# A change to a kernel

A Trainium2 kernel in Tile for eight cores. Each change is traced through the code before it is run; then its result is given, and at the end why.

## The inputs

From the reference program:

~~~python
kernel_name = 'mk_conv_preact_d2_conv_nchw256_0dce19'
~~~

The reference program's inputs, by name, type and shape, before any split over the cores:

~~~text
x: bfloat16 [16, 256, 64, 64]
L0_conv_W_qkv: bfloat16 [384, 256]
L0_conv_W_out: bfloat16 [256, 128]
L0_conv_b_out: bfloat16 [256]
L0_conv_g_norm: bfloat16 [256]
L0_conv_g_out: bfloat16 [256]
L1_conv_w_qkv: bfloat16 [768, 256]
L1_conv_w_dw: bfloat16 [768, 1, 5, 5]
L1_conv_w_pw: bfloat16 [96, 8, 8]
L1_conv_w_proj: bfloat16 [256, 512]
L1_conv_bn_gamma: bfloat16 [256]
L1_conv_bn_beta: bfloat16 [256]
L1_conv_bn_mean: bfloat16 [256]
L1_conv_bn_var: bfloat16 [256]
~~~

## The kernel

This version passes the check below.

~~~python
import contextlib
import ml_dtypes
import numpy as np
import concourse.bass as bass
import concourse.tile as tile
from concourse import mybir
from concourse.libnrt import ArmIdentity
from concourse.kernels.custom_comms.operand import get_peer_info
DT = mybir.dt
BF = DT.bfloat16
F32 = DT.float32
AF = mybir.ActivationFunctionType
ALU = mybir.AluOpType
AX = mybir.AxisListType
POOL = mybir.EngineType.Pool
CORES = ("core_a", "core_b", "hbm")
GROUPS = [list(range(8))]
NIMG = 2
OUT_CHUNKS = 4
OUT_PX = 4096 // OUT_CHUNKS
STAGE = 546
FIRST_STORES = 8
FIRST_SENDS = 4
def input_shard_spec():
    return {
        "x": (CORES, None, None, None),
        "L1_conv_w_dw": (CORES, None, None, None),
        "L1_conv_w_pw": (CORES, None, None),
    }
def _tap_selection():
    s = np.zeros((100, 2, 24, 32), np.float32)
    for half in range(2):
        for q in range(24):
            r, yo, xo = q // 8, (q % 8) // 4, q % 4
            for ys in range(2):
                for xs in range(4):
                    ky, kx = 2 * r + ys - yo, 4 * half + xs - xo
                    if 0 <= ky < 5 and 0 <= kx < 5:
                        for c in range(4):
                            s[c * 25 + ky * 5 + kx, half, q, c * 8 + ys * 4 + xs] = 1.0
    return s
def _block_mask(n):
    i = np.arange(128) // n
    return (i[:, None] == i[None, :]).astype(np.float32)
class Kernel:
    def __init__(self, tc, ins, outs):
        self.tc, self.nc, self.ins, self.out = tc, tc.nc, ins, outs[0]
        self.flip = 0
    def act(self, out, in_, func=AF.Copy, **kw):
        return self.nc.scalar.activation(out, in_, func, **kw)
    def evict_biased(self, out, in_, bias):
        self.flip ^= 1
        if self.flip:
            self.act(out, in_, AF.Identity, bias=bias)
        else:
            self.nc.vector.tensor_scalar(out, in_, bias, None, ALU.add)
    def transpose(self, out, in_):
        k = in_.shape[0]
        self.nc.tensor.transpose(out, in_, self.ident[0:k, 0:k])
    def column(self, pool, name, n):
        nc = self.nc
        t = pool.tile([128, n], BF, name=f"{name}_b")
        nc.sync.dma_start(out=t[:], in_=self.ins[name][:].rearrange("(b p) -> p b", p=128))
        f = self.const.tile([128, n], F32, name=f"{name}_f")
        nc.vector.tensor_copy(f[:], t[:])
        return f
    def table(self, name, array, dtype=BF, pool=None, queue=None):
        nc = self.nc
        array = array.astype(ml_dtypes.bfloat16 if dtype == BF else np.float32)
        t = (pool or self.const).tile(list(array.shape), dtype, name=name)
        (queue or nc.scalar).dma_start(out=t[:], in_=nc.inline_tensor(array, name=name + "_src")[:, :])
        return t
    def constants(self):
        nc, const = self.nc, self.const
        self.ident = self.table("ident", np.eye(128))
        self.mean8 = self.table("mean8", _block_mask(8) / 8.0, F32)
        self.ones = const.tile([128, 128], BF, name="ones")
        nc.vector.memset(self.ones[:], 1.0)
        self.eps = const.tile([128, 3], F32, name="eps")
        for i, e in enumerate((1e-5, 1e-12, 1e-15)):
            nc.vector.memset(self.eps[:, i : i + 1], e)
    def late_constants(self):
        self.mask32 = self.table("mask32", _block_mask(32) * 32.0**-0.5, F32, queue=self.nc.sync)
        self.mask8 = self.table("mask8", _block_mask(8), F32, queue=self.nc.sync)
        xs = np.arange(128) % 4
        self.edge = self.table("edge", np.stack([xs >= 2, xs < 2], 1), F32, queue=self.nc.sync)
        head = np.arange(128) // 8
        pick = head[:, None] == np.arange(32)[None, :]
        self.pick = self.table("pick", pick, F32, queue=self.nc.sync)
        self.spread = self.table("spread", np.tile(pick.T, (4, 1)), queue=self.nc.sync)
    def rsqrt(self, out, in_, eps_col, tmp):
        self.act(tmp, in_, AF.Ln, bias=self.eps[:, eps_col : eps_col + 1])
        self.act(out, tmp, AF.Exp, scale=-0.5)
    def conv_weights(self, setup):
        nc, tc, ins = self.nc, self.tc, self.ins
        dw = setup.tile([12, 200], BF, name="dw")
        nc.scalar.dma_start(out=dw[:], in_=ins["L1_conv_w_dw"][:, :, :, :].rearrange("(g c) u a b -> g (c u a b)", g=12))
        pw = setup.tile([96, 8], BF, name="pw")
        nc.scalar.dma_start(out=pw[:], in_=ins["L1_conv_w_pw"][:, :, :].rearrange("g o c -> (g o) c"))
        rep = self.table("rep", np.tile(np.repeat(np.eye(8), 8, 1), (1, 2)), pool=setup)
        sel = self.table("sel", _tap_selection().reshape(100, 1536), pool=setup)
        sel = sel[:].rearrange("k (a b c) -> k a b c", a=2, b=24)
        dwT = setup.tile([100, 2, 12], BF, name="dwT")
        for hf in range(2):
            pt = self.ps_a.tile([128, 1024], BF, name="psa")
            self.transpose(pt[0:100, 0:12], dw[:, 100 * hf : 100 * hf + 100])
            nc.vector.tensor_copy(dwT[:, hf, :], pt[0:100, 0:12])
        pwT = setup.tile([8, 96], BF, name="pwT")
        pt = self.ps_a.tile([128, 1024], BF, name="psa")
        self.transpose(pt[0:8, 0:96], pw[:])
        nc.vector.tensor_copy(pwT[:], pt[0:8, 0:96])
        pr = self.ps_b.tile([128, 512], F32, name="psb")
        nc.tensor.matmul(pr[:, 0:96], rep[:], pwT[:], start=True, stop=True)
        pwr = setup.tile([128, 12, 8], BF, name="pwr")
        nc.vector.tensor_copy(pwr[:], pr[:, 0:96].rearrange("p (g o) -> p g o", g=12))
        ps = self.ps_a.tile([128, 512], F32, name="psa")
        taps = dwT[:].rearrange("k f (h t) -> k f t h", t=3)
        for q in range(24):
            for half in range(2):
                for hf in range(2):
                    row = 64 * half + 32 * hf
                    nc.tensor.matmul(
                        ps[row : row + 32, 12 * q : 12 * q + 12],
                        sel[:, half, q, :],
                        taps[:, hf],
                        start=True,
                        stop=True,
                        tile_position=(0, row),
                    )
        band = setup.tile([128, 3, 4, 24], BF, name="band")
        for t in range(3):
            nc.vector.tensor_copy(band[:, t], ps[:, 0:288].rearrange("p (q t h) -> p t h q", t=3, h=4)[:, t])
        wl = setup.tile([128, 3, 4, 192], BF, name="wl")
        pwv = pwr[:].rearrange("p (h t) o -> p t h o", t=3)
        for t in range(3):
            for h in range(4):
                if t:
                    o = wl[:, t, h].rearrange("p (q o) -> p q o", o=8)
                    i0 = band[:, t, h].unsqueeze(2).to_broadcast([128, 24, 8])
                    i1 = pwv[:, t, h].unsqueeze(1).to_broadcast([128, 24, 8])
                else:
                    o = wl[:, t, h].rearrange("p (r o x) -> p r o x", r=3, o=8)
                    i0 = band[:, t, h].rearrange("p (r x) -> p r x", r=3).unsqueeze(2).to_broadcast([128, 3, 8, 8])
                    i1 = pwv[:, t, h].unsqueeze(1).unsqueeze(3).to_broadcast([128, 3, 8, 8])
                nc.vector.tensor_tensor(o, i0, i1, ALU.mult)
        wp = setup.tile([128, 6, 2, 192], BF, name="wpair")
        for half in range(2):
            for e in range(2):
                nc.sync.dma_start(
                    out=wp[64 * e : 64 * e + 64, :, half, :],
                    in_=wl[64 * half : 64 * half + 64].rearrange("p t (g e) f -> p (t g) e f", e=2)[:, :, e],
                )
        self.wd = self.dram.tile([128, 8, 2304], BF, name="wd")
        gather = contextlib.ExitStack()
        cc = gather.enter_context(tc.collective(replica_groups=GROUPS, shared_outs=[self.wd[:]], sems=1))
        inc = cc.remote_dma_broadcast_einops(
            self.wd[:], wp[:].rearrange("p a b f -> p (a b f)"), remote_sem=cc.sems[0], repeat="R p f -> S p R f"
        )
        def finish():
            cc.wait_inc(cc.sems[0], inc, acquire=[self.wd[:]])
            gather.close()
        return finish
    def weights0(self, setup):
        nc, ins, const, V = self.nc, self.ins, self.const, self.nc.vector
        self.w0 = const.tile([128, 2, 384], BF, name="w0")
        nat = setup.tile([128, 3, 256], BF, name="nat0")
        nc.sync.dma_start(out=nat[:], in_=ins["L0_conv_W_qkv"][:, :].rearrange("(b p) c -> p b c", p=128))
        g_norm = self.column(setup, "L0_conv_g_norm", 2)
        gn16 = const.tile([128, 2], F32, name="gn16")
        V.tensor_scalar(gn16[:], g_norm[:], 16.0, None, ALU.mult)
        for cb in range(2):
            pt = self.ps_a.tile([128, 1024], BF, name="psa")
            for b in range(3):
                self.transpose(pt[:, 128 * b : 128 * b + 128], nat[:, b, 128 * cb : 128 * cb + 128])
            V.tensor_scalar(self.w0[:, cb, :], pt[:, 0:384], gn16[:, cb : cb + 1], None, ALU.mult)
        g_out = self.column(setup, "L0_conv_g_out", 2)
        b_out = self.column(setup, "L0_conv_b_out", 2)
        self.g16 = const.tile([128, 2], F32, name="g16")
        V.tensor_scalar(self.g16[:], g_out[:], 16.0, None, ALU.mult)
        self.b_out = b_out
        self.bg = const.tile([128, 2], F32, name="bg")
        V.tensor_tensor(self.bg[:], b_out[:], self.g16[:], ALU.mult)
        self.wo = const.tile([128, 256], BF, name="wo")
        nat = setup.tile([128, 2, 128], BF, name="nat1")
        nc.sync.dma_start(out=nat[:], in_=ins["L0_conv_W_out"][:, :].rearrange("(b p) c -> p b c", p=128))
        pt = self.ps_a.tile([128, 1024], BF, name="psa")
        for b in range(2):
            self.transpose(pt[:, 128 * b : 128 * b + 128], nat[:, b, :])
        V.tensor_copy(self.wo[:], pt[:, 0:256])
    def weights1(self, setup):
        nc, ins, const, V = self.nc, self.ins, self.const, self.nc.vector
        gamma = self.column(setup, "L1_conv_bn_gamma", 2)
        beta = self.column(setup, "L1_conv_bn_beta", 2)
        mean = self.column(setup, "L1_conv_bn_mean", 2)
        var = self.column(setup, "L1_conv_bn_var", 2)
        tmp = const.tile([128, 2], F32, name="bntmp")
        inv = const.tile([128, 2], F32, name="bninv")
        self.rsqrt(inv[:], var[:], 0, tmp[:])
        V.tensor_tensor(inv[:], inv[:], gamma[:], ALU.mult)
        self.bnb = const.tile([128, 2], F32, name="bnb")
        V.tensor_tensor(tmp[:], mean[:], inv[:], ALU.mult)
        V.tensor_tensor(self.bnb[:], beta[:], tmp[:], ALU.subtract)
        self.w1 = const.tile([128, 2, 3, 2, 128], BF, name="w1")
        nat = setup.tile([128, 6, 256], BF, name="nat2")
        nc.sync.dma_start(out=nat[:], in_=ins["L1_conv_w_qkv"][:, :].rearrange("(b p) c -> p b c", p=128))
        for cb in range(2):
            pt = self.ps_a.tile([128, 1024], BF, name="psa")
            for b in range(6):
                self.transpose(pt[:, 128 * b : 128 * b + 128], nat[:, b, 128 * cb : 128 * cb + 128])
            src = pt[:, 0:768].rearrange("p (u h t d) -> p t u h d", u=2, t=3, d=8)
            for t in range(3):
                V.tensor_copy(self.w1[:, cb, t, :, :].rearrange("p u (h d) -> p u h d", d=8), src[:, t])
        self.wp = const.tile([128, 4, 256], BF, name="wp")
        nat = setup.tile([128, 2, 512], BF, name="nat3")
        nc.sync.dma_start(out=nat[:], in_=ins["L1_conv_w_proj"][:, :].rearrange("(b p) c -> p b c", p=128))
        for ob in range(2):
            V.tensor_scalar(nat[:, ob, :], nat[:, ob, :], inv[:, ob : ob + 1], None, ALU.mult)
        pt = self.ps_a.tile([128, 1024], BF, name="psa")
        for blk in range(4):
            for ob in range(2):
                o = 256 * blk + 128 * ob
                self.transpose(pt[:, o : o + 128], nat[:, ob, 128 * blk : 128 * blk + 128])
        V.tensor_copy(self.wp[:].rearrange("p a b -> p (a b)"), pt[:])
    def follow(self, one, behind):
        order = mybir.DependencyInfo(mybir.DependencyClass.NoSync, mybir.DependencyReason.DATA)
        self.tc.add_manual_dep(one.ins, behind.ins.name, order, reason="order on one queue")
    def group_norm(self, src, ring, spare=None, behind=None):
        nc, V = self.nc, self.nc.vector
        st = self.small.tile([128, 2, 8, 6], F32, name="bnst" + ring)
        mv = self.small.tile([128, 2, 2], F32, name="bnmv" + ring)
        sq = self.small.tile([128, 2], F32, name="gnsq" + ring)
        for cb in range(2):
            first = 4 if cb and spare is not None else 0
            for c in range(first, 8):
                one = V.bn_stats(st[:, cb, c, :], src[:, cb, 512 * c : 512 * c + 512])
                if behind is not None:
                    self.follow(one, behind)
            V.bn_aggr(mv[:, cb, :], st[:, cb, first:, :])
        V.tensor_tensor(sq[:], mv[:, :, 0], mv[:, :, 0], ALU.mult)
        V.tensor_tensor(mv[:, :, 1], mv[:, :, 1], sq[:], ALU.add)
        if spare is not None:
            sums = self.small.tile([128, 2], F32, name="gnsums")
            xh = src[:, 1, 0:2048]
            self.act(spare[:, 0:2048], xh, AF.Copy, scale=1.0 / 2048, accum_out=sums[:, 0:1])
            self.act(spare[:, 2048:4096], xh, AF.Square, scale=2048.0**-0.5, accum_out=sums[:, 1:2])
            V.tensor_tensor(sums[:], sums[:], mv[:, 1, :], ALU.add)
            V.tensor_scalar(mv[:, 1, :], sums[:], 0.5, None, ALU.mult)
        ps = (self.ps_b if ring == "psb" else self.ps_a).tile([128, 512], F32, name=ring)
        nc.tensor.matmul(ps[:, 0:4], self.mean8[:], mv[:].rearrange("p a b -> p (a b)"), start=True, stop=True)
        g = self.small.tile([128, 2, 2], F32, name="gng" + ring)
        V.tensor_copy(g[:].rearrange("p a b -> p (a b)"), ps[:, 0:4])
        V.tensor_tensor(sq[:], g[:, :, 0], g[:, :, 0], ALU.mult)
        V.tensor_tensor(sq[:], g[:, :, 1], sq[:], ALU.subtract)
        V.tensor_scalar(sq[:], sq[:], 0.0, None, ALU.max)
        rstd = self.small.tile([128, 2], F32, name="gnrstd" + ring)
        nb = self.small.tile([128, 2], F32, name="gnnb" + ring)
        tmp = self.small.tile([128, 2], F32, name="gntmp" + ring)
        self.rsqrt(rstd[:], sq[:], 0, tmp[:])
        V.tensor_tensor(nb[:], g[:, :, 0], rstd[:], ALU.mult)
        V.tensor_scalar(nb[:], nb[:], -1.0, None, ALU.mult)
        return rstd, nb
    def load(self, img, X):
        nc = self.nc
        xin = self.ins["x"][img].rearrange("(cb p) h w -> p cb (h w)", p=128)
        for cb in range(2):
            for k in range(2):
                nc.sync.dma_start(out=X[:, cb, 2048 * k : 2048 * k + 2048], in_=xin[:, cb, 2048 * k : 2048 * k + 2048])
    def sum_squares(self, ps, t0, sq):
        for k in range(4):
            for cb in range(2):
                self.nc.tensor.matmul(
                    ps[:, t0 + k : t0 + k + 1],
                    sq[:, cb, 128 * k : 128 * k + 128],
                    self.ones[:, 0:1],
                    start=cb == 0,
                    stop=cb == 1,
                )
    def wide(self, ring, dtype=F32):
        pool = {"psa": self.ps_a, "psb": self.ps_b, "psq": self.ps_q}[ring]
        return pool.tile([128, 512 if dtype == F32 else 1024], dtype, name=ring)
    def layer0_norm(self, img, X):
        self.qT = self.l0.tile([128, 4096], BF, name="qT")
        rstd, nb = self.group_norm(X, "psb", self.qT[:] if img == 0 else None, self.kmaxed if img else None)
        for k in range(4):
            for cb in range(2):
                xc = X[:, cb, 1024 * k : 1024 * k + 1024]
                self.nc.vector.tensor_scalar(xc, xc, rstd[:, cb : cb + 1], nb[:, cb : cb + 1], ALU.mult, ALU.add)
    def layer0(self, img, X):
        nc, V, T = self.nc, self.nc.vector, self.nc.tensor
        xin = self.ins["x"][img].rearrange("(cb p) h w -> p cb (h w)", p=128)
        qT = self.qT
        r_kv, r_q, r_t = ("psb", "psq", "psb") if img else ("psa", "psb", "psq")
        if img == 0:
            V.tensor_copy(self.next_x[:].rearrange("p c (k x) -> p c k x", k=2)[:, :, :, 0], X[:, :, 4094:4096])
        ssq = self.ps_q.tile([128, 512], F32, name="psq")
        lnq = self.small.tile([128, 32], F32, name="lnq")
        iv = self.small.tile([128, 32], F32, name="ivq", bufs=2)
        for c in range(8):
            xc = X[:, :, 512 * c : 512 * c + 512]
            sq = self.l0.tile([128, 2, 512], BF, name="sq", bufs=2)
            self.act(sq[:, 0], xc[:, 0], AF.Square)
            (nc.gpsimd if img else V).tensor_tensor(sq[:, 1], xc[:, 1], xc[:, 1], ALU.mult)
            self.sum_squares(ssq, 4 * c, sq)
            if c % 4 == 3:
                h = slice(16 * (c // 4), 16 * (c // 4) + 16)
                self.rsqrt(iv[:, h], ssq[:, h], 1, lnq[:, h])
        KV = self.l0.tile([128, 32, 258], BF, name="KV")
        V.memset(KV[:, :, 256:258], 1.0)
        K = KV[:, :, 0:128]
        mt = self.l0.tile([128, 8, 128], BF, name="kmax")
        for t4 in range(8):
            psq = self.wide(r_q)
            for pr in range(2):
                ps = self.wide(r_kv)
                for k in range(2):
                    t = 4 * t4 + 2 * pr + k
                    xt = X[:, :, 128 * t : 128 * t + 128]
                    kq = 2 * pr + k
                    for cb in range(2):
                        T.matmul(psq[:, 128 * kq : 128 * kq + 128], xt[:, cb], self.w0[:, cb, 0:128], start=cb == 0, stop=cb == 1)
                        T.matmul(ps[:, 256 * k : 256 * k + 256], xt[:, cb], self.w0[:, cb, 128:384], start=cb == 0, stop=cb == 1)
                    self.act(KV[:, t, 0:256], ps[:, 256 * k : 256 * k + 256], scale=iv[:, t : t + 1])
            qv = psq[:].rearrange("p (a d) -> p a d", d=32)
            mx = self.small.tile([128, 16], F32, name="qmx", bufs=2)
            V.tensor_reduce(mx[:], qv, AX.X, ALU.max)
            qs = self.l0.tile([128, 512], F32, name="qs", bufs=2)[:].rearrange("p (a b) -> p a b", b=32)
            V.tensor_tensor(qs, qv, mx[:].unsqueeze(2).to_broadcast([128, 16, 32]), ALU.subtract)
            eq = self.l0.tile([128, 512], BF, name="eq", bufs=2)[:].rearrange("p (a b) -> p a b", b=32)
            for k in range(4):
                t = 4 * t4 + k
                self.act(
                    eq[:, 4 * k : 4 * k + 4].rearrange("p a b -> p (a b)"),
                    qs[:, 4 * k : 4 * k + 4].rearrange("p a b -> p (a b)"),
                    AF.Exp,
                    scale=iv[:, t : t + 1],
                )
            sm = self.small.tile([128, 16], F32, name="qsum", bufs=2)
            V.tensor_reduce(sm[:], eq, AX.X, ALU.add)
            rs = self.small.tile([128, 16], F32, name="qrec", bufs=2)
            V.reciprocal(rs[:], sm[:])
            normalise = V if img == 0 and t4 < 3 else nc.gpsimd
            normalise.tensor_tensor(eq, eq, rs[:].unsqueeze(2).to_broadcast([128, 16, 32]), ALU.mult)
            pt = self.wide(r_t, BF)
            for k in range(4):
                self.transpose(pt[:, 128 * k : 128 * k + 128], eq[:, 4 * k : 4 * k + 4, :].rearrange("p a b -> p (a b)"))
            V.tensor_copy(qT[:, 512 * t4 : 512 * t4 + 512], pt[:, 0:512])
            if t4 == 3:
                V.tensor_tensor(mt[:], K[:, 0:8], K[:, 8:16], ALU.max)
            elif t4 > 3 and t4 % 2:
                V.tensor_tensor(mt[:], mt[:], K[:, 4 * t4 - 4 : 4 * t4 + 4], ALU.max)
        w = 4
        while w >= 1:
            V.tensor_tensor(mt[:, 0:w], mt[:, 0:w], mt[:, w : 2 * w], ALU.max)
            w //= 2
        pt = self.ps_b.tile([128, 1024], BF, name="psb")
        self.transpose(pt[:, 0:128], mt[:, 0, :])
        km = self.small.tile([128, 1], F32, name="km")
        self.kmaxed = V.tensor_reduce(km[:], pt[:, 0:128], AX.X, ALU.max)
        dg = self.small.tile([128, 128], BF, name="kdiag")
        V.tensor_scalar(dg[:], self.ident[:], km[:, 0:1], None, ALU.mult)
        ps = self.ps_b.tile([128, 512], F32, name="psb")
        T.matmul(ps[:, 0:128], self.ones[:], dg[:], start=True, stop=True)
        mb = self.small.tile([128, 128], BF, name="kmb")
        V.tensor_copy(mb[:], ps[:, 0:128])
        ctx = self.ps_q.tile([128, 512], F32, name="psq")
        for part in range(4):
            Kp = K[:, 8 * part : 8 * part + 8]
            V.tensor_tensor(Kp, Kp, mb[:].unsqueeze(1).to_broadcast([128, 8, 128]), ALU.subtract)
            self.act(Kp, Kp, AF.Exp)
            for t in range(8 * part, 8 * part + 8):
                T.matmul(ctx[:, 0:129], KV[:, t, 0:128], KV[:, t, 128:257], start=t == 0, stop=t == 31)
        rd = self.small.tile([128, 1], F32, name="krec")
        V.reciprocal(rd[:], ctx[:, 128:129])
        cn = self.small.tile([128, 128], BF, name="ctxn")
        V.scalar_tensor_tensor(cn[:], ctx[:, 0:128], rd[:, 0:1], self.mask32[:], ALU.mult, ALU.mult)
        pt = self.ps_b.tile([128, 1024], BF, name="psb")
        self.transpose(pt[:, 0:128], cn[:])
        ct = self.small.tile([128, 128], BF, name="ctxT")
        V.tensor_copy(ct[:], pt[:, 0:128])
        ps = self.ps_b.tile([128, 512], F32, name="psb")
        T.matmul(ps[:, 0:256], ct[:], self.wo[:], start=True, stop=True)
        Mt = self.small.tile([128, 256], BF, name="Mt")
        V.tensor_copy(Mt[:], ps[:, 0:256])
        for c in range(8):
            sl = slice(512 * c, 512 * c + 512)
            xr = self.l0.tile([128, 2, 512], BF, name="xr", bufs=2)
            nc.sync.dma_start(out=xr[:], in_=xin[:, :, sl])
            og = self.l0.tile([128, 2, 512], BF, name="og", bufs=2)
            s2 = self.l0.tile([128, 2, 512], BF, name="sq", bufs=2)
            for ob in range(2):
                ps = self.wide(r_kv)
                T.matmul(ps[:], Mt[:, 128 * ob : 128 * ob + 128], qT[:, sl], start=True, stop=True)
                self.act(s2[:, ob, :], ps[:], AF.Square, bias=self.b_out[:, ob : ob + 1])
                if ob and img == 0:
                    self.act(og[:, ob, :], ps[:], AF.Identity, scale=self.g16[:, ob : ob + 1], bias=self.bg[:, ob : ob + 1])
                else:
                    V.tensor_scalar(og[:, ob, :], ps[:], self.g16[:, ob : ob + 1], self.bg[:, ob : ob + 1], ALU.mult, ALU.add)
            ssq = self.ps_q.tile([128, 512], F32, name="psq")
            self.sum_squares(ssq, 0, s2)
            ln = self.small.tile([128, 4], F32, name="lno", bufs=2)
            iv = self.small.tile([128, 4], BF, name="ivo", bufs=2)
            self.rsqrt(iv[:], ssq[:, 0:4], 1, ln[:])
            ps = self.ps_b.tile([128, 512], F32, name="psb")
            for k in range(4):
                T.matmul(
                    ps[:, 128 * k : 128 * k + 128],
                    iv[:, k : k + 1].to_broadcast([128, 128]),
                    self.ident[:],
                    start=True,
                    stop=True,
                )
            ivb = self.l0.tile([128, 512], BF, name="eq", bufs=2)
            self.act(ivb[:], ps[:])
            for ob in range(2):
                (nc.gpsimd if ob and img == 0 else V).tensor_tensor(og[:, ob, :], og[:, ob, :], ivb[:], ALU.mult)
                (V, nc.gpsimd)[ob].tensor_tensor(X[:, ob, sl], og[:, ob, :], xr[:, ob, :], ALU.add)
    def layer0_second(self):
        self.layer0_norm(1, self.next_x)
        self.layer0(1, self.next_x)
    def kv_weights(self, blk, Tk, Tv):
        nc, V, T = self.nc, self.nc.vector, self.nc.tensor
        acc = self.ps_a.tile([128, 512], F32, name="psa")
        for i in range(32):
            T.matmul(acc[:, 0:129], Tk[:, i, :], Tv[:, i, 0:129], start=i == 0, stop=i == 31)
        kv = self.small.tile([128, 128], BF, name="kvB")
        V.tensor_tensor(kv[:], acc[:, 0:128], self.mask8[:], ALU.mult)
        ks = self.small.tile([128, 1], F32, name="ksum")
        V.tensor_copy(ks[:], acc[:, 128:129])
        D = self.small.tile([128, 32], BF, name=f"D{blk}")
        V.tensor_scalar(D[:], self.pick[:], ks[:, 0:1], None, ALU.mult)
        pt = self.ps_a.tile([128, 1024], BF, name="psa")
        self.transpose(pt[:, 0:128], kv[:])
        kt = self.small.tile([128, 128], BF, name="kvT")
        V.tensor_copy(kt[:], pt[:, 0:128])
        ps = self.ps_a.tile([128, 512], F32, name="psa")
        T.matmul(ps[:, 0:256], kt[:], self.wp[:, blk, :], start=True, stop=True)
        Fw = self.small.tile([128, 256], BF, name=f"F{blk}")
        V.tensor_copy(Fw[:], ps[:, 0:256])
        self.D[blk], self.F[blk] = D, Fw
    def bank(self):
        if self.img:
            return self.ps_b.tile([128, 512], F32, name="psb")
        return self.ps_a.tile([128, 512], F32, name="psa")
    def reciprocals(self, blk, half):
        T = self.nc.tensor
        q = self.Q[blk]
        ps = self.bank()
        for j in range(4):
            px = 2048 * half + 512 * j
            T.matmul(
                ps[32 * j : 32 * j + 32, :], self.D[blk][:], q[:, px : px + 512], start=True, stop=True, tile_position=(0, 32 * j)
            )
        self.act(ps[:], ps[:], AF.Ln, bias=self.eps[:, 2:3])
        r = self.l1.tile([128, 512], BF, name="r1", bufs=2)
        self.act(r[:], ps[:], AF.Exp, scale=-1.0)
        return blk, half, r
    def scale_q(self, blk, half, r):
        V, T = self.nc.vector, self.nc.tensor
        q = self.Q[blk]
        for j in range(4):
            px = 2048 * half + 512 * j
            pr = self.bank()
            T.matmul(
                pr[:], self.spread[32 * j : 32 * j + 32, :], r[32 * j : 32 * j + 32, :], start=True, stop=True, tile_position=(32 * j, 0)
            )
            V.tensor_tensor(q[:, px : px + 512], q[:, px : px + 512], pr[:], ALU.mult)
    def project(self, X, t, u):
        nc, T = self.nc, self.nc.tensor
        st = self.st[self.st_turn]
        self.st_turn ^= 1
        xv = X[:].rearrange("p cb (i y j x) -> p cb y x i j", i=32, y=2, j=16, x=4)
        for y in range(2):
            for x in range(4):
                ps = self.ps_a.tile([128, 512], F32, name="psa")
                for cb in range(2):
                    T.matmul(ps[:], self.w1n[:, cb, t, u, :], xv[:, cb, y, x], start=cb == 0, stop=cb == 1)
                ph, base = self.phase(y, x)
                self.evict_biased(st[:, ph, base : base + 512], ps[:], self.qkvb[:, 2 * t + u : 2 * t + u + 1])
        return st
    def phase(self, y, x):
        return 4 * y + (x + 2) % 4, 17 if x >= 2 else 16
    def pixel_major(self, st, dst, relu):
        for y in range(2):
            for xp in range(2):
                pt = self.ps_a.tile([128, 1024], BF, name="psa")
                for k in range(8):
                    ph, base = self.phase(y, 2 * xp + k // 4)
                    lo = base + 128 * (k % 4)
                    self.transpose(pt[:, 128 * k : 128 * k + 128], st[:, ph, lo : lo + 128])
                n = 8 * (2 * y + xp)
                src = pt[:].rearrange("p (a b) -> p a b", a=8)
                if relu:
                    self.nc.vector.tensor_scalar(dst[:, n : n + 8, 0:128], src, 0.0, None, ALU.max)
                else:
                    self.nc.vector.tensor_copy(dst[:, n : n + 8, 0:128], src)
    def windows(self, st, t, u, part):
        nc = self.nc
        W = self.l1.tile([128, 1536], BF, name="W", bufs=3)
        r0 = 4 * u + 2 * part
        nc.sync.dma_start(
            out=W[:].rearrange("p (r f) -> p r f", r=2), in_=self.wd[:, r0 : r0 + 2, 768 * t : 768 * t + 768]
        )
        G = self.l1.tile([128, 2, 4, STAGE], BF, name="G", bufs=3)
        for k in range(4):
            src = st[64 * part + 16 * k : 64 * part + 16 * k + 16]
            self.last_dma = nc.sync.dma_start(out=G[:, 0, k, :], in_=src)
        nc.gpsimd.tensor_copy(G[:, 1, :, 0:544], G[:, 0, :, 1:545])
        for half in range(2):
            edge = G[:, half, :, 0:544].rearrange("p k (i j) -> p k i j", j=16)[:, :, :, 15 * half]
            self.act(edge, edge, scale=self.edge[:, half : half + 1])
        self.send_first()
        self.drip()
        return G, W
    def conv(self, unit, t, part, dst):
        nc, T = self.nc, self.nc.tensor
        steps = [(half, r) for half in range(2) for r in range(3)]
        G, W = unit
        W = W[:].rearrange("p (g b r f) -> p g b r f", g=4, b=2, r=3)
        for pair in range(2):
            ps = [self.ps_a.tile([128, 512], F32, name="psa") for _ in range(2)]
            if t == 0:
                for n, (half, r) in enumerate(steps):
                    for pl in range(2):
                        for e in range(2):
                            rows = slice(64 * e, 64 * e + 64)
                            T.matmul(
                                ps[e][64 * pl : 64 * pl + 64, :],
                                W[rows, 2 * pair + pl, half, r, :],
                                G[rows, half, 2 * pair + pl, 16 * r : 16 * r + 512],
                                start=n == 0,
                                stop=n == 5,
                                tile_position=(64 * e, 64 * pl),
                            )
                qs = self.l1.tile([128, 2, 512], BF, name="qagg", bufs=2)
                for e in range(2):
                    self.act(qs[:, e, :], ps[e][:], AF.Relu)
                    for pl in range(2):
                        h = 8 * part + 2 * (2 * pair + pl) + e
                        nc.gpsimd.dma_start(
                            out=dst[8 * h : 8 * h + 8, :].rearrange("o (x f) -> o x f", x=8), in_=qs[64 * pl : 64 * pl + 64, e, :]
                        )
                continue
            for m in range(2):
                for k in range(4):
                    for n, (half, r) in enumerate(steps):
                        lo = 16 * (8 * (2 * pair + m) + r)
                        for e in range(2):
                            rows = slice(64 * e, 64 * e + 64)
                            T.matmul(
                                ps[e][:].rearrange("p (m x g o) -> p m x g o", m=2, x=8, g=4)[:, m, :, k, :],
                                G[rows, half, k, lo : lo + 128],
                                W[rows, k, half, r, :],
                                start=n == 0,
                                stop=n == 5,
                                tile_position=(64 * e, 0),
                            )
            for e in range(2):
                o = dst[:, 16 * pair : 16 * pair + 16, 64 * part : 64 * part + 64]
                o = o.rearrange("p x (g e o) -> p x g e o", g=4, e=2)[:, :, :, e, :]
                self.act(o, ps[e][:].rearrange("p (x g o) -> p x g o", x=16, g=4), AF.Relu if t == 1 else AF.Copy)
    def prepare(self, X):
        nc, V, T = self.nc, self.nc.vector, self.nc.tensor
        rstd, nb = self.group_norm(X, "psa")
        nbb = self.small.tile([128, 2], BF, name="nbb")
        V.tensor_copy(nbb[:], nb[:])
        self.w1n = self.l1.tile([128, 2, 3, 2, 128], BF, name="w1n", bufs=2)
        for cb in range(2):
            V.tensor_scalar(self.w1n[:, cb], self.w1[:, cb], rstd[:, cb : cb + 1], None, ALU.mult)
        ps = self.ps_a.tile([128, 512], F32, name="psa")
        for b in range(6):
            for cb in range(2):
                T.matmul(ps[:, b : b + 1], self.w1[:, cb, b // 2, b % 2, :], nbb[:, cb : cb + 1], start=cb == 0, stop=cb == 1)
        self.qkvb = self.small.tile([128, 6], F32, name="qkvb", bufs=2)
        V.tensor_copy(self.qkvb[:], ps[:, 0:6])
    def raw_q(self, st, u):
        for y in range(2):
            for x in range(4):
                ph, base = self.phase(y, x)
                o = self.Q[u][:, 512 * (4 * y + x) : 512 * (4 * y + x) + 512]
                self.nc.vector.tensor_scalar(o, st[:, ph, base : base + 512], 0.0, None, ALU.max)
    def attention(self, xs, second):
        Tk, Tv = self.pm
        self.img = 0
        self.prepare(xs[0])
        stq = self.project(xs[0], 0, 0)
        q0 = self.windows(stq, 0, 0, 0)
        for img in range(NIMG):
            X = xs[img]
            self.img = img
            self.Q = [self.lq.tile([128, 4096], BF, name=f"Q{b}") for b in range(4)]
            self.D, self.F = {}, {}
            for u in range(2):
                q1 = self.windows(stq, 0, u, 1)
                self.raw_q(stq, u)
                r0 = self.reciprocals(2, 0) if u else None
                stk = self.project(X, 1, u)
                k0 = self.windows(stk, 1, u, 0)
                r1 = self.reciprocals(2, 1) if u else None
                self.pixel_major(stk, Tk, True)
                if u:
                    self.scale_q(*r0)
                self.conv(q0, 0, 0, self.Q[2 + u])
                k1 = self.windows(stk, 1, u, 1)
                if img and u:
                    self.await_first(1)
                    self.pending += self.first_stores(1, xs[0][:])
                if u:
                    self.scale_q(*r1)
                stv = self.project(X, 2, u)
                self.pixel_major(stv, Tv, False)
                self.kv_weights(u, Tk, Tv)
                self.conv(q1, 0, 1, self.Q[2 + u])
                v0 = self.windows(stv, 2, u, 0)
                r0 = self.reciprocals(u, 0)
                self.conv(k0, 1, 0, Tk)
                v1 = self.windows(stv, 2, u, 1)
                if img and u == 0:
                    self.await_first(0)
                    self.pending = list(self.first_stores(0, xs[0][:]))
                self.scale_q(*r0)
                r1 = self.reciprocals(u, 1)
                self.conv(k1, 1, 1, Tk)
                self.scale_q(*r1)
                if u == 0:
                    stq = self.project(X, 0, 1)
                    q0 = self.windows(stq, 0, 1, 0)
                self.conv(v0, 2, 0, Tv)
                self.conv(v1, 2, 1, Tv)
                self.kv_weights(2 + u, Tk, Tv)
                if u == 0 and img == 0:
                    second()
            last = [self.reciprocals(3, half) for half in range(2)]
            if img == 0:
                self.prepare(xs[1])
                stq = self.project(xs[1], 0, 0)
                q0 = self.windows(stq, 0, 0, 0)
            for one in last:
                self.scale_q(*one)
            if img == 0:
                self.project_out(0, X, X[:].rearrange("p o (c x) -> p o c x", c=OUT_CHUNKS))
                self.sends = list(range(2 * FIRST_SENDS))
        for one in self.pending:
            self.store(*one, behind=self.last_dma)
        self.pending = []
    def project_out(self, img, X, y):
        nc, V, T = self.nc, self.nc.vector, self.nc.tensor
        for c in range(OUT_CHUNKS):
            for s in range(OUT_PX // 512):
                for ob in range(2):
                    ps = self.ps_a.tile([128, 512], F32, name="psa")
                    for pr in range(4):
                        i = (c * OUT_PX + s * 512) // 128 + pr
                        for blk in range(4):
                            Q = self.Q[blk][:]
                            rhs = Q.rearrange("p (y x i j) -> p i y j x", y=2, x=4, i=32)[:, i]
                            T.matmul(
                                ps[:, 128 * pr : 128 * pr + 128],
                                self.F[blk][:, 128 * ob : 128 * ob + 128],
                                rhs,
                                start=blk == 0,
                                stop=blk == 3,
                            )
                    px = c * OUT_PX + s * 512
                    V.scalar_tensor_tensor(
                        y[:, ob, c, s * 512 : s * 512 + 512], ps[:], self.bnb[:, ob : ob + 1], X[:, ob, px : px + 512], ALU.add, ALU.add
                    )
            if img:
                self.deliver(c, self.rx[c], y[:, :, c], True, own=c == 0)
                px = slice(c * OUT_PX, (c + 1) * OUT_PX)
                for ob in range(2):
                    self.store(self.out_view(1, ob)[0][:, px], y[:, ob, c])
                    self.store(self.out_view(1, ob)[1:8][:, :, px].rearrange("r p x -> p r x"), self.rx[c][:, :, ob, :])
    def deliver(self, n, to_tile, y, wait, own=False):
        tc, cc = self.tc, self.cc
        for arm in tc.SwitchCoreId([POOL], n=128):
            rank = arm.logical % 8
            base = arm.logical - rank
            if rank:
                to = get_peer_info(arm.pa, self.pa[base])
                cc.remote_dma(
                    to_tile[:, rank - 1] if wait else to_tile[rank - 1],
                    y,
                    remote_sem=cc.sems[n],
                    pid=to.peer_pid,
                    routing_id=to.peer_routing_id,
                    dma_engine_mask=to.peer_dma_mask,
                )
            else:
                if own:
                    to = get_peer_info(arm.pa, arm.pa)
                    own = cc.sems[-1]
                    cc.remote_dma(
                        self.own[:],
                        self.ones[:, 0:16],
                        remote_sem=own,
                        pid=to.peer_pid,
                        routing_id=to.peer_routing_id,
                        dma_engine_mask=to.peer_dma_mask,
                    )
                    cc.wait_inc(own, bin(to.peer_dma_mask).count("1"), acquire=[self.own[:]])
                if wait:
                    self.arrive(arm, n, to_tile[:])
    def arrive(self, arm, n, to_tile, sends=1):
        base = arm.logical - arm.logical % 8
        total = sum(bin(get_peer_info(self.pa[base + r], arm.pa).peer_dma_mask).count("1") for r in range(1, 8))
        self.cc.wait_inc(self.cc.sems[n], sends * total, acquire=[to_tile])
    def send_first(self, n=1):
        X = self.first
        for _ in range(min(n, len(self.sends))):
            k = self.sends.pop(0)
            ob, n = divmod(k, FIRST_SENDS)
            piece = slice(n * 4096 // FIRST_SENDS, (n + 1) * 4096 // FIRST_SENDS)
            self.deliver(ob, self.rd[:, :, ob, piece], X[:, ob, piece], False, own=k == 0)
    def await_first(self, ob):
        for arm in self.tc.SwitchCoreId([POOL], n=128):
            if arm.logical % 8 == 0:
                self.arrive(arm, ob, self.rd[:, :, ob], FIRST_SENDS)
    def out_view(self, img, ob):
        return self.out[:, :, :, :].rearrange("(r m) (o p) h w -> m o r p (h w)", m=NIMG, o=2)[img, ob]
    def store(self, out, in_, behind=None):
        one = self.nc.sync.dma_start(out=out, in_=in_, cond=self.is0)
        if behind is not None:
            self.follow(one, behind)
    def first_stores(self, ob, y):
        n = 4096 // FIRST_STORES
        yield self.out_view(0, ob)[0], y[:, ob]
        for c in range(FIRST_STORES):
            px = slice(n * c, n * c + n)
            yield self.out_view(0, ob)[1:8][:, :, px], self.rd[:, :, ob, px]
    def drip(self):
        for _ in range(min(3, len(self.pending))):
            self.store(*self.pending.pop(0), behind=self.last_dma)
    def run(self):
        tc, nc = self.tc, self.nc
        pid = nc.sync.partition_id()
        self.is0 = pid == 0
        self.pa = {ArmIdentity(k, n=128).logical: ArmIdentity(k, n=128).pa for k in range(128)}
        with (
            nc.allow_low_precision(reason="bf16 activations"),
            tc.tile_pool(name="dram", bufs=1, space=bass.MemoryType.DRAM) as self.dram,
            tc.sbuf_pool(name="const", bufs=1) as self.const,
            tc.sbuf_pool(name="small", bufs=1) as self.small,
            tc.sbuf_pool(name="xbuf", bufs=1) as xbuf,
            tc.sbuf_pool(name="lq", bufs=1) as self.lq,
            tc.psum_pool(name="ps_a", bufs=5) as self.ps_a,
            tc.psum_pool(name="ps_b", bufs=2) as self.ps_b,
            tc.psum_pool(name="ps_q", bufs=1) as self.ps_q,
        ):
            self.rd = self.dram.tile([7, 128, 2, 4096], BF, name="rd")
            self.own = self.dram.tile([128, 16], BF, name="own")
            xs = [xbuf.tile([128, 2, 4096], BF, name=f"X{i}") for i in range(NIMG)]
            self.load(0, xs[0])
            nc.scalar.preload_act_table_set("natural_log_exp_and_others")
            self.constants()
            with tc.sbuf_pool(name="l0", bufs=1) as self.l0:
                with tc.sbuf_pool(name="setup", bufs=1) as setup:
                    self.next_x = xs[1]
                    self.layer0_norm(0, xs[0])
                    gathered = self.conv_weights(setup)
                    self.weights0(setup)
                    self.late_constants()
                    self.layer0(0, xs[0])
                    self.load(1, xs[1])
                    self.weights1(setup)
                    gathered()
                with (
                    tc.sbuf_pool(name="l1", bufs=1, reuse_waits="tile") as self.l1,
                    tc.collective(replica_groups=GROUPS, shared_outs=[self.rd[:], self.own[:]], sems=3, alternate_barrier_sems=True) as self.cc,
                ):
                    self.st = [self.l1.tile([128, 8, STAGE], BF, name=f"st{i}") for i in range(2)]
                    self.st_turn = 0
                    self.pm = (self.l1.tile([128, 32, 128], BF, name="Tk"), self.l1.tile([128, 32, 130], BF, name="Tv"))
                    for s in self.st:
                        nc.vector.memset(s[:, :, 0:17], 0.0)
                        nc.vector.memset(s[:, :, 528:STAGE], 0.0)
                    nc.gpsimd.memset(self.pm[1][:, :, 128:130], 1.0)
                    self.pending, self.sends, self.first = [], [], xs[0]
                    self.attention(xs, self.layer0_second)
            with tc.sbuf_pool(name="receive", bufs=1, reuse_waits="tile") as receive:
                self.rx = [receive.tile([128, 7, 2, OUT_PX], BF, name=f"rx{c}") for c in range(OUT_CHUNKS)]
                with tc.collective(
                    replica_groups=GROUPS,
                    shared_outs=[r[:] for r in self.rx] + [self.own[:]],
                    sems=OUT_CHUNKS + 1,
                    alternate_barrier_sems=True,
                ) as self.cc:
                    y = xs[0][:].rearrange("p a b -> p (a b)").rearrange("p (c o x) -> p o c x", c=OUT_CHUNKS, o=2)
                    self.project_out(1, xs[1], y)
def kernel(tc, ins, outs):
    Kernel(tc, ins, outs).run()
~~~

## The check

Each version is built for the chip and then run in the instruction-level simulator with its race detector on. The run must end, and the outputs must be finite and agree with the reference within bounds. A version can fail by a data race, a semaphore race, a deadlock, NaN or inf, wrong values, a read of memory that it has not written, or a refusal by the build. The simulator fills memory that was never written with NaN and refuses most reads of bytes that still belong to an earlier tile. Tile gives a tile its slot at its first write; tiles of one tag take their slots in the order in which the code first writes them, while other ready work may be reordered; a deadlock over slots is found when the kernel is built. The race detector takes semaphore waits and drains, with what follows from them, as order. Queue order serves between TensorE's matmuls and transposes, except in the row-tile case below; on another engine it does not order a compute instruction's write after an earlier compute instruction's read, whatever the distance. It also counts as data races, when nothing orders them, two engines on one PSUM bank and 32-partition quadrant, reads included; two matmuls from different row tiles of one tiling mode into one bank and quadrant; and two Pool instructions in which different Q7 cores both read or both write the same 16 partitions, the cores being counted from each operand's start partition. A wait on an engine's compute instruction covers its earlier compute instructions. Most reads of SBUF or PSUM bytes last written under another tensor's name are refused, padding included.

## Change 1, to the kernel above

~~~diff
--- before.py
+++ after.py
@@ -504,17 +504,28 @@
         for k in range(4):
             src = st[64 * part + 16 * k : 64 * part + 16 * k + 16]
             self.last_dma = nc.sync.dma_start(out=G[:, 0, k, :], in_=src)
-        nc.gpsimd.tensor_copy(G[:, 1, :, 0:544], G[:, 0, :, 1:545])
-        for half in range(2):
-            edge = G[:, half, :, 0:544].rearrange("p k (i j) -> p k i j", j=16)[:, :, :, 15 * half]
-            self.act(edge, edge, scale=self.edge[:, half : half + 1])
+        self.loaded.append(G)
         self.send_first()
         self.drip()
         return G, W
+    def shift(self, evicted=None, sent=None):
+        if not self.loaded:
+            return
+        G = self.loaded.pop(0)
+        one = self.nc.gpsimd.tensor_copy(G[:, 1, :, 0:544], G[:, 0, :, 1:545])
+        if sent is not None:
+            self.follow(one, sent)
+        for half in range(2):
+            edge = G[:, half, :, 0:544].rearrange("p k (i j) -> p k i j", j=16)[:, :, :, 15 * half]
+            one = self.act(edge, edge, scale=self.edge[:, half : half + 1])
+            if evicted is not None:
+                self.follow(one, evicted)
     def conv(self, unit, t, part, dst):
         nc, T = self.nc, self.nc.tensor
         steps = [(half, r) for half in range(2) for r in range(3)]
         G, W = unit
+        while any(one is G for one in self.loaded):
+            self.shift()
         W = W[:].rearrange("p (g b r f) -> p g b r f", g=4, b=2, r=3)
         for pair in range(2):
             ps = [self.ps_a.tile([128, 512], F32, name="psa") for _ in range(2)]
@@ -533,12 +544,14 @@
                             )
                 qs = self.l1.tile([128, 2, 512], BF, name="qagg", bufs=2)
                 for e in range(2):
-                    self.act(qs[:, e, :], ps[e][:], AF.Relu)
+                    evicted = self.act(qs[:, e, :], ps[e][:], AF.Relu)
                     for pl in range(2):
                         h = 8 * part + 2 * (2 * pair + pl) + e
-                        nc.gpsimd.dma_start(
+                        sent = nc.gpsimd.dma_start(
                             out=dst[8 * h : 8 * h + 8, :].rearrange("o (x f) -> o x f", x=8), in_=qs[64 * pl : 64 * pl + 64, e, :]
                         )
+                if pair == 0:
+                    self.shift(evicted, sent)
                 continue
             for m in range(2):
                 for k in range(4):
@@ -557,7 +570,9 @@
             for e in range(2):
                 o = dst[:, 16 * pair : 16 * pair + 16, 64 * part : 64 * part + 64]
                 o = o.rearrange("p x (g e o) -> p x g e o", g=4, e=2)[:, :, :, e, :]
-                self.act(o, ps[e][:].rearrange("p (x g o) -> p x g o", x=16, g=4), AF.Relu if t == 1 else AF.Copy)
+                evicted = self.act(o, ps[e][:].rearrange("p (x g o) -> p x g o", x=16, g=4), AF.Relu if t == 1 else AF.Copy)
+            if pair == 0:
+                self.shift(evicted)
     def prepare(self, X):
         nc, V, T = self.nc, self.nc.vector, self.nc.tensor
         rstd, nb = self.group_norm(X, "psa")
@@ -584,6 +599,7 @@
         self.prepare(xs[0])
         stq = self.project(xs[0], 0, 0)
         q0 = self.windows(stq, 0, 0, 0)
+        self.shift()
         for img in range(NIMG):
             X = xs[img]
             self.img = img
@@ -634,6 +650,7 @@
                 self.prepare(xs[1])
                 stq = self.project(xs[1], 0, 0)
                 q0 = self.windows(stq, 0, 0, 0)
+                self.shift()
             for one in last:
                 self.scale_q(*one)
             if img == 0:
@@ -774,6 +791,7 @@
                         nc.vector.memset(s[:, :, 0:17], 0.0)
                         nc.vector.memset(s[:, :, 528:STAGE], 0.0)
                     nc.gpsimd.memset(self.pm[1][:, :, 128:130], 1.0)
+                    self.loaded = []
                     self.pending, self.sends, self.first = [], [], xs[0]
                     self.attention(xs, self.layer0_second)
             with tc.sbuf_pool(name="receive", bufs=1, reuse_waits="tile") as receive:
~~~

### Trace

1. The hunks, in order.
- `windows`: the Pool copy `G[:, 1, :, 0:544] <- G[:, 0, :, 1:545]` and the two ScalarE edge scalings leave the function; `G` is appended to the Python list `self.loaded`. Touches tag `G` (`[128, 2, 4, 546]` bf16, bufs=3).
- New `shift`: pops the oldest `G`, emits the same three instructions, optionally with NoSync `follow` edges: the copy behind `sent`, the scalings behind `evicted`.
- `conv` head: shifts until its own `G` is out of the list.
- `conv`, t == 0: keeps the handles of the Relu eviction into `qagg` and of the Pool DMA into `Q`; calls `shift(evicted, sent)` after pair 0.
- `conv`, t != 0: keeps the eviction handle; calls `shift(evicted)` after pair 0.
- `attention`: a bare `shift()` after each `q0 = self.windows(stq, 0, 0, 0)`.
- `run`: `self.loaded = []`.
No pool, shape, PSUM tag or semaphore count changes.

2. Is every `G` shifted exactly once, before its matmuls? The list by hand, img 0, u = 0:
- prologue: q0 loaded, shifted at once; list [].
- `q1`, `k0` loaded: [q1, k0]. `conv(q0)`: not in the list; after pair 0 pops q1: [k0].
- `k1` loaded: [k0, k1]. `conv(q1)` pops k0: [k1].
- `v0`: [k1, v0]. `conv(k0)` pops k1: [v0].
- `v1`: [v0, v1]. `conv(k1)` pops v0: [v1].
- next q0' (`windows(stq, 0, 1, 0)`): [v1, q0']. `conv(v0)` pops v1; `conv(v1)` pops q0': [].
For u = 1 the list starts empty with q0' shifted, and the pattern repeats without a new q0: `conv(v0)` pops v1, `conv(v1)` finds `not self.loaded` and returns. After img 0, `windows(stq, 0, 0, 0)` is followed by the bare `shift()`, so img 1 starts as img 0 did. The last trip (img 1, u = 1) ends with the list empty. Each `G` is popped once, always during the previous `conv`, so the `while` loop body never runs. The edge scaling is in place and a double application never occurs.

3. Are the bytes the matmuls read written first? `conv` reads `G[rows, half, k, 16*r : 16*r+512]` with r up to 2, columns up to 544, and `lo : lo+128` with the largest `lo = 16*(8*3+2) = 416`, also ending at 544. Half 0 is written by the four DMAs over all 546 columns; half 1 by the copy over 0:544. In program order the copy for `q1` sits inside `conv(q0)`, ahead of `conv(q1)`; the same holds for every unit by step 2. Nothing unwritten is read, and the copy still precedes the half 0 scaling, so it reads unscaled data as before.

4. Does anything change the copy's source between load and delayed shift? The source is `G[:, 0]`, not the staging tile `st`. `project` overwrites `st` alternately, but the DMAs out of `st` remain in `windows` at their old place. `G[:, 0]` has no other writer until its shift. The values are the same as before.

5. Slots of tag `G`, bufs=3. Number the tiles in load order: 0 q0, 1 q1, 2 k0, 3 k1, 4 v0, 5 v1, 6 q0'. The first write is still the DMA in `windows`, so the order of taking slots is unchanged. Tile 3 needs tile 0 released: `conv(q0)` precedes `k1 = ...`. Tile 4 needs tile 1: `conv(q1)` precedes `v0`. Tile 5 needs tile 2: `conv(k0)` precedes `v1`. Tile 6 needs tile 3: `conv(k1)` precedes it. Tile 7 (q1 of u = 1) needs tile 4: `conv(v0)` is earlier. A tile's shift lies before its own `conv`, so its last accessor is still that `conv`, and no lifetime grows. Three slots suffice, and tag `W` follows the same count.

6. Do the new ordering edges close a cycle? Every `follow(one, behind)` has `behind` emitted earlier in program order than `one`. Take `conv(q0)`: the copy for q1 goes behind the pair 0 `Q` DMA, which needs the Relu, which needs q0's matmuls, which need q0's shift, done in the prologue. The scalings for q1 go behind that Relu and need the copy. None of these predecessors needs q1's shift. Pair 1 of `conv(q0)` reads only q0's `G`. Slot waits also point backward: `qagg` (bufs=2) for `conv(q1)` pair 0 needs `conv(q0)` pair 0's DMAs; `psa` (bufs=5) holds two per pair; `Q[2+u]` for img 1 needs `project_out(0, ...)`, emitted before the loop's next trip. With all edges backward, program order is itself a valid schedule.

7. Neighbours on the Pool queue. `send_first` and `await_first` emit `SwitchCoreId` blocks on Pool. In img 1, u = 0, `await_first(0)` follows `v1 = ...`; core 0 blocks there until four sends from each of seven peers arrive. The sends come from `windows`: q1, k0, k1, v0 give k = 0..3, all ahead of the wait. A peer's sends depend on nothing that core 0 does after that wait. The shift of v0 now falls after `await_first(0)`, in `conv(k1)`; the wait needs nothing from that shift, so this is a delay only. For ob = 1 the sends k = 4..7 come at v1, q0', q1, k0, and `await_first(1)` follows k1. The counts are untouched.

8. Are the handles valid? `act` returns `nc.scalar.activation(...)`, and `follow` uses `.ins` and `.ins.name`, as it does for `self.kmaxed` and for `self.last_dma`, a DMA. Each edge joins two instructions of one queue: Pool copy behind Pool-issued DMA, ScalarE behind ScalarE. For t != 0, `sent` is None and that edge is skipped. `self.loaded` is set before `attention` runs. The Pool copy has SBUF operands only, both starting at partition 0.

9. Which waits went with the moved block? None is lost: the copy's read of the DMA-written half, the ScalarE write to column 16*i of half 0 after the Pool read, and the matmul reads after the scalings are tracked through the tile's access history at the new place. The NoSync edges add order and are not relied on for data. The edge to `sent` says nothing of DMA completion, and none is needed, since `qs` and `Q` are disjoint from `G`. Successive Pool copies work on different `G` slots with core k on partitions 16k..16k+15 for both operands, so no two Q7 cores share partitions.

10. Weighing. No fault was found: data, slot counts and semaphore counts are unchanged, and only the position of three instructions per unit moves. The riskiest new access is the matmul read of `G[:, 1]` after a deferred copy; it is closed by the `shift` after pair 0 of the preceding `conv`, with `while any(one is G for one in self.loaded): self.shift()` as a backstop. The remaining risk is a build-time deadlock from the new edges near the Pool switch blocks, which steps 6 and 7 give no ground for. The forecast is a pass.

Verdict before the run: it passes the check (chance of passing: 88 in 100).

### Result

The version passed the check.

## Why change 1 passed

A near version read memory that it had not written, or went out of bounds:

~~~text
concourse.bass_interp.WorkerFailure: Worker process crashed during simulation: 1 (exit code 1), 2 (exit code 1), 3 (exit code 1), 4 (exit code 1), 5 (exit code 1), 6 (exit code 1), 7 (exit code 1), 8 (exit code 1)
Worker 1 raised RuntimeError: Attempt to read data for sbuf tensor G_4943 (id: 375) accessed memory that's potentially conflicting with
- G_3721 (line 503, id: 343)
(The other workers' errors are in this exception's `raised`, and on stderr.)
~~~

From that version to this one:

~~~diff
--- before.py
+++ after.py
@@ -525,4 +525,6 @@
         steps = [(half, r) for half in range(2) for r in range(3)]
         G, W = unit
+        while any(one is G for one in self.loaded):
+            self.shift()
         W = W[:].rearrange("p (g b r f) -> p g b r f", g=4, b=2, r=3)
         for pair in range(2):
@@ -649,4 +651,5 @@
                 stq = self.project(xs[1], 0, 0)
                 q0 = self.windows(stq, 0, 0, 0)
+                self.shift()
             for one in last:
                 self.scale_q(*one)
~~~

The change holds because every `G` is shifted once, in program order, before its own `conv`. Only the Pool copy in `shift` fills `G[:, 1, :, 0:544]`, and the edge scaling then rewrites one column in 16 in place; the four DMAs in `windows` fill half 0 alone. This rule comes from the code.

Most units are shifted after pair 0 of the preceding `conv`. The weak place is image 1's first unit, `q0 = self.windows(stq, 0, 0, 0)` under `if img == 0:`, since no `conv` runs between that load and `conv(q0, ...)`.

The near version had neither the `self.shift()` after that load nor the `while any(one is G for one in self.loaded)` loop. Its list at `conv(q0, ...)` was [q0, q1, k0], and q0 was popped only after pair 0. The pair 0 matmuls with half = 1 therefore read bytes that this tile had not written. With `bufs=3` the slot still held an older tile's data, which is the refusal in the message: G_4943 conflicting with G_3721. G_4943 is likely that q0 tile; the message names no instruction.

In the passing version the bare `self.shift()` writes half 1 first, and the `while` body never runs. By the list count either line alone would close the gap (not run).

On a chip. No chip run of this version is shown, and a pass in the simulator leaves that open.

The trace in hindsight. Step 2 decided it: the list run by hand, including the bare `shift()` before image 1, the gap behind the near version's failure. Step 2's "always during the previous `conv`" is false for the first q0 of each image, which the bare `shift()` pops. Step 10 named the `shift` after pair 0 as the closing line; for image 1's q0 it is the bare `shift()`.

Step 7 is false in "core 0 blocks there until four sends from each of seven peers arrive": `cc.wait_inc` itself holds no engine here; later accesses to `self.rd[:, :, ob]` wait for the count. The v0 shift is not held by it, so "a delay only" falls too. The send counts stand.

Steps 6, 8 and 9 assumed builder behaviour: scheduling, handles, dependency tracking. The pass settles those and step 10's deadlock doubt, for build and simulator.

To carry over. When the instructions that finish a tile are deferred through a list that later calls pop, run the list by hand across every loop boundary, the prefetch for the next outer trip included, and check that each tile is popped before its first reader.
